# A change to a kernel

A Trainium2 kernel in raw Bass. Each change is traced through the code before it is run; then its result is given, and at the end why.

## The inputs

The reference program's inputs, by name, type and shape:

~~~text
L0_attn_x: float32 [16, 256, 128]
L0_attn_W_kv: float32 [128, 32]
L0_attn_g_kv: float32 [32]
L0_attn_W_kdec: float32 [32, 128]
L0_attn_W_vdec: float32 [32, 128]
L0_attn_W_q: float32 [128, 64]
L0_attn_W_qdec: float32 [64, 128]
L0_attn_W_krope: float32 [128, 512]
L0_attn_W_qrope: float32 [64, 512]
L0_attn_W_o: float32 [128, 128]
L0_ffn_router_w: float32 [128, 8]
L0_ffn_router_b: float32 [8]
L0_ffn_routed_w1: float32 [8, 128, 64]
L0_ffn_routed_w3: float32 [8, 128, 64]
L0_ffn_routed_w2: float32 [8, 64, 128]
L0_ffn_shared_w1: float32 [2, 128, 64]
L0_ffn_shared_w3: float32 [2, 128, 64]
L0_ffn_shared_w2: float32 [2, 64, 128]
L1_attn_Wq: float32 [128, 128]
L1_attn_Wk: float32 [128, 128]
L1_attn_Wv: float32 [128, 128]
L1_attn_Wo: float32 [128, 128]
L1_attn_rel_emb: float32 [32, 16]
L1_ffn_gate_w: float32 [8, 128]
L1_ffn_gate_b: float32 [8]
L1_ffn_w1: float32 [8, 512, 128]
L1_ffn_b1: float32 [8, 512]
L1_ffn_w2: float32 [8, 128, 512]
L1_ffn_b2: float32 [8, 128]
L2_attn_Wq: float32 [128, 256]
L2_attn_Wk: float32 [128, 256]
L2_attn_Wv: float32 [128, 256]
L2_attn_Wo: float32 [256, 128]
L2_ffn_gamma_light: float32 [128]
L2_ffn_wq_light: float32 [128, 512]
L2_ffn_wkv_light: float32 [128, 1024]
L2_ffn_wo_light: float32 [512, 128]
L2_ffn_q_routing_token: float32 [128]
L2_ffn_kv_routing_token: float32 [128]
L2_ffn_gamma_heavy: float32 [128]
L2_ffn_wq_heavy: float32 [128, 512]
L2_ffn_wkv_heavy: float32 [1024, 128]
L2_ffn_wo_heavy: float32 [512, 128]
L3_attn_Wqkv_w: float32 [3072, 128]
L3_attn_Wqkv_b: float32 [3072]
L3_attn_Wo_w: float32 [128, 1024]
L3_attn_Wo_b: float32 [128]
L3_attn_ghost: float32 [16]
L3_ffn_index_b: int32 [256]
L3_ffn_index_t: int32 [256]
L3_ffn_sw1: float32 [64, 128]
L3_ffn_sb1: float32 [64]
L3_ffn_sw2: float32 [64, 128]
L3_ffn_sb2: float32 [64]
L3_ffn_sw3: float32 [128, 64]
L3_ffn_sb3: float32 [128]
L3_ffn_s_ln_g: float32 [64]
L3_ffn_s_ln_b: float32 [64]
L3_ffn_sg_w: float32 [1, 128]
L3_ffn_sg_b: float32 [1]
L3_ffn_eg_w: float32 [8, 128]
L3_ffn_eg_b: float32 [8]
L3_ffn_exp_bias: float32 [8]
L3_ffn_ew1: float32 [8, 64, 128]
L3_ffn_eb1: float32 [8, 64]
L3_ffn_ew2: float32 [8, 64, 128]
L3_ffn_eb2: float32 [8, 64]
L3_ffn_ew3: float32 [8, 128, 64]
L3_ffn_eb3: float32 [8, 128]
L3_ffn_sel_ln_g: float32 [64]
L3_ffn_sel_ln_b: float32 [64]
~~~

## The kernel

This version passes the check below. Parts that the changes do not touch are left out, as marked.

~~~python
import math
from contextlib import ExitStack
import numpy as np
import concourse.bass as bass
from concourse import mybir
ALU = mybir.AluOpType
ACT = mybir.ActivationFunctionType
AX = mybir.AxisListType
F32 = mybir.dt.float32
U32 = mybir.dt.uint32
P = 128
BATCH, SEQ, DM = 16, 256, 128
TILES = BATCH * SEQ // P
# ... lines 14 to 16 left out
CREDIT = 1
BANK = 512
W_COLS = (5760, 8944)
def rope_tables(dim, heads_rows, content, scale, through=1.0):
# ... lines 21 to 25 left out
    one = np.concatenate([np.full((content, SEQ), through, np.float32), c], 0)
    two = np.concatenate([np.zeros((content, SEQ), np.float32), s], 0)
# ... lines 28 to 71 left out
    at, out, resident, staged = 0, {}, [], {}
# ... lines 73 to 81 left out
class Core:
    def __init__(self, nc, ctx, dram):
        self.nc, self.dram = nc, dram
        self.at, table, _ = shape_constants()
        self.X = ctx.enter_context(nc.sbuf_tensor("X", [P, TILES, DM], F32))
        self.XT = ctx.enter_context(nc.sbuf_tensor("XT", [P, (BATCH + 2) * SEQ], F32))
        self.cst = ctx.enter_context(nc.sbuf_tensor("cst", [P, table.shape[1]], F32))
        self.mv = ctx.enter_context(nc.sbuf_tensor("mv", [P, TILES, 2], F32))
        self.rstd = ctx.enter_context(nc.sbuf_tensor("rstd", [P, TILES], F32))
        self.W = [ctx.enter_context(nc.sbuf_tensor(f"W{i}", [P, W_COLS[i]], F32)) for i in range(2)]
        self.bank = [ctx.enter_context(nc.psum_tensor(f"bank{i}", [P, BANK], F32)) for i in range(8)]
        self.weights_in = [ctx.enter_context(nc.semaphore(f"weights_in{k}")) for k in range(8)]
        self.carried = ctx.enter_context(nc.semaphore("carried"))
        self.consts_in = ctx.enter_context(nc.semaphore("consts_in"))
    def const(self, name, rows=P):
        if name in STAGED:
            return weight(self, STAGED[name], name)[0:rows, :]
        a, n = self.at[name]
        return self.cst[0:rows, a:a + n]
def place_weights(items, region_cols):
    at, out = 0, {}
    for name, rows, cols in items:
        out[name] = (rows, at, cols)
        at += cols
# ... lines 106 to 112 stand in the diff
        ("l1_wv", 128, 128), ("l1_rel", 32, 16), ("l1_wo", 128, 256), ("rope8q", 128, 512), ("rope8k", 128, 512), ("bucket", 128, 383),
        ("future", 128, 383)],
# ... lines 115 to 130 left out
LAYOUT = {k: place_weights(v, W_COLS[k % 2]) for k, v in WEIGHTS.items()}
def weight(core, k, name):
    rows, at, cols = LAYOUT[k][name]
    return core.W[k % 2][0:rows, at:at + cols]
def load_weights(core, eng, k):
    for name, rows, cols in WEIGHTS[k]:
# ... lines 137 to 141 left out
        eng.dma_start(weight(core, k, name), src).then_inc(core.weights_in[k], 16)
# ... lines 143 to 162 left out
def normalize_stage(core, ctx, n, into=None, beside=None, next_weights=(), follow=None):
    nc, X, XT = core.nc, core.X, core.XT
    G = 4
    GROUPS = TILES // G
# ... lines 167 to 248 left out
class Epilogue:
    def __init__(self, wo):
        self.wo = wo
    def alloc(self, sb, B):
        pass
    def dve(self, dve, core, B, S, i, e, xt, y):
        dve.tensor_tensor(xt, y, xt, ALU.add).then_inc(S["residual"], 1)
def bias_setup_stage(core, ctx, bias):
# ... lines 257 to 262 left out
    with ExitStack() as mem:
        mem.callback(retire, core, credited)
        rows = mem.enter_context(nc.sbuf_tensor("bias_rows_sb", [16, 383], F32))
# ... lines 266 to 283 left out
        def _(sp):
            give_credit(sp, credited)
            sp.wait_ge(rows_out, 1 + CREDIT)
            sp.dma_start(scratch, rows[:, :]).then_inc(rows_stored, 16)
# ... lines 288 to 291 left out
        def _(act):
            for g in range(8):
                act.wait_ge(flip_mm, g + 1 + CREDIT)
                act.activation(bias[:, 2 * g:2 * g + 2, :].rearrange("p h c -> p (h c)"), core.bank[g % 2][:, :],
                               ACT.Copy).then_inc(flip_out, 1)
def opening_stage(core, ctx, F, rkv, next_weights=()):
    nc, X, XT, bank = core.nc, core.X, core.XT, core.bank
    G = 4
    GROUPS = TILES // G
# ... lines 301 to 303 left out
    with ExitStack() as mem:
        mem.callback(retire, core, credited)
        sb = lambda s, shape: mem.enter_context(nc.sbuf_tensor(f"open_{s}", shape, F32))
# ... lines 307 to 309 left out
        fold_in, gained, folded, folded_out = sem("fold_in"), sem("gained"), sem("folded"), sem("folded_out")
        turned, copied, latents, squared, summed = sem("turned"), sem("copied"), sem("latents"), sem("squared"), sem("summed")
# ... lines 312 to 319 stand in the diff
        ident = core.const("ident")
        block = mem.enter_context(nc.Block())
        @block.sync
        def _(sp):
            give_credit(sp, credited)
            sp.dma_start(core.cst[:, :], core.dram["consts"]).then_inc(core.consts_in, 16)
            for name in EARLY[0]:
                sp.dma_start(weight(core, 0, name), core.dram[name]).then_inc(fold_in, 16)
            x = core.dram["x"].rearrange("(t p) d -> p t d", p=P)
            for k in range(LOADS):
                part = slice(k * TILES // LOADS, (k + 1) * TILES // LOADS)
                sp.dma_start(X[:, part, :], x[:, part, :]).then_inc(x_loaded[k], 16)
            for k in next_weights:
                load_weights(core, sp, k)
# ... lines 334 to 342 stand in the diff
            pe.wait_ge(core.consts_in, 16)
            def multiply(h):
# ... lines 345 to 349 left out
            def sums(h):
                pe.wait_ge(squared, h + 1 + CREDIT)
                for k in range(4):
                    mm = pe.matmul(bank[2][:, 16 * h + 4 * k:16 * h + 4 * k + 4], squares[:, h, k * P:(k + 1) * P], means,
                                   start=True, stop=True)
# ... lines 355 to 362 stand in the diff
                if g == GROUPS // 2:
                    multiply(0)
                if g == GROUPS - 2:
# ... lines 366 to 369 left out
        def _(act):
            nc.scalar.preload_act_table_set("sqrt_and_others")
            for g in range(GROUPS):
                act.wait_ge(turned, g + 1 + CREDIT)
                act.activation(XT[:, g * BANK:(g + 1) * BANK], bank[g][:, :], ACT.Copy).then_inc(copied, 1)
                if g in (GROUPS // 2 + 1, GROUPS - 1):
                    h = g // (GROUPS - 1)
# ... lines 377 to 379 left out
            act.activation(std[:, :], rkv[:, 0:TILES], ACT.Sqrt).then_inc(std_ready, 1)
        @block.vector
        def _(dve):
            dve.wait_ge(credited[-1], CREDIT)
            dve.memset(XT[:, TOK:], 0.0)
            dve.memset(rkv[:, TILES:], 0.0)
            dve.wait_ge(fold_in, 16 * len(EARLY[0]) + CREDIT)
# ... lines 387 to 397 stand in the diff
            dve.tensor_scalar(rkv[:, 0:TILES].rearrange("p (h c k) -> p h c k", h=2, c=4),
                              bank[2][:, 0:TILES].rearrange("p (h k c) -> p h c k", h=2, k=4), 1e-6, None, ALU.add
                              ).then_inc(mean_ready, 1)
            dve.wait_ge(std_ready, 1 + CREDIT)
            dve.reciprocal(rkv[:, 0:TILES], std[:, :])
class Narrow:
    H = 16
    def __init__(self, dv, per, early, late, place, column, late_first=False):
        self.dv, self.per, self.place, self.column = dv, per, place, column
        self.blocks = self.H // (4 * per)
        self.cols = self.blocks * P
        early, late = [(0, heads, P) for heads in early], [(1, heads, SEQ) for heads in late]
        self.units = late + early if late_first else early + late
        self.late_first = late_first
        self.quads = len(self.units) // 4
        self.second = len(late if late_first else early) // 4
        self.at = {}
        for qt in range(2):
            order = [h for t, heads, kw in self.units if t == qt for h in heads]
            for n, h in enumerate(order):
                self.at[qt, h] = n
        self.slot = {}
        for h in range(self.H):
            block, group, k = column(h)
            self.slot[h] = (block * 4 + group) * per + k
# ... lines 423 to 427 left out
    def runs(self, u):
        qt, heads, kw = self.units[u]
        out = []
        for n, h in enumerate(heads):
            r0, rows, c, x = self.place(h)
# ... lines 433 to 440 left out
L0_HEADS = Narrow(
# ... lines 442 to 461 left out
    return sorted(range(hd.H), key=lambda h: hd.slot[h])
# ... lines 463 to 472 left out
def narrow_stage(core, ctx, n, hd, steps, epilogue, next_weights=(), head_bias=False, weights_of=None):
    nc, X, XT = core.nc, core.X, core.XT
    wk = n if weights_of is None else weights_of
    H, units, blocks, cols, per = hd.H, hd.units, hd.blocks, hd.cols, hd.per
    NQ = hd.quads
# ... lines 478 to 484 left out
    sb = lambda s, shape, dt=F32: mem.enter_context(nc.sbuf_tensor(f"a{n}_{s}", shape, dt))
    with mem:
        mem.callback(retire, core, credited)
        sbank, tbank, O, PRE = core.bank[0:4], core.bank[4:6], core.bank[6], core.bank[7]
        lanes = steps.lanes
        y_bank, d_bank = (0, 1) if lanes == 1 else (3, 1)
        YB, DB = sbank[y_bank], sbank[d_bank]
        LANE = [PRE, sbank[0]]
        FIRST = [PRE, O, tbank[0], tbank[1]]
        B = {}
        B["xs"] = [sb(f"xs{i}", [P, SEQ]) for i in range(2)]
# ... lines 496 to 503 left out
        on = sb("on", [P, cols])
        B["bias"] = sb("bias", [P, H, SEQ]) if head_bias else None
        S = {}
# ... lines 507 to 519 left out
        NS = steps.count
# ... lines 521 to 570 left out
        def _(pe):
            pe.wait_ge(core.weights_in[wk], loaded_count(wk))
            def scores(i, s):
                b, q = divmod(s, NQ)
                steps.wait_q_and_k(pe, S, 2 * i + b, q)
                if q == 0:
                    if isinstance(i, int) and i == 0 and s == 0:
                        pe.wait_ge(S["step_out0"], NS // lanes + CREDIT)
                pe.wait_ge(S["masked"], total(i, 2 * U, 4 * s) + CREDIT)
                if lanes == 2:
                    pe.wait_ge(S["step_out1"], total(i, NS, b * NS // 2 + NS // 2 + q * NS // NQ // 2) + CREDIT)
# ... lines 582 to 584 left out
                if steps.content:
                    for j in range(4):
                        qt, heads, kw = units[4 * q + j]
                        r0, rows, c, x = hd.place(heads[0])
# ... lines 589 to 591 left out
                for j, col, heads in [r for four in zip(*work, strict=True) for r in four]:
                    qt, all_heads, kw = units[4 * q + j]
                    r0, rows, c, x = hd.place(heads[0])
# ... lines 595 to 610 left out
            def values(i, s):
# ... lines 612 to 615 left out
                if q == 0:
                    per_lane = NS // lanes
                    pe.wait_ge(S[steps.out_of(NS - 1)], total(i, 2 * per_lane, (s // NQ + 1) * per_lane) + CREDIT)
# ... lines 619 to 631 left out
            def masks_done(i, s, j):
                pe.wait_ge(S["masked"], total(i, 2 * U, 4 * s + j + 1 if in_loop(i) else 0) + CREDIT)
# ... lines 634 to 648 left out
            def repeat_turn(i, s, e):
                masks_done(i, s, r_bank(e))
                pe.wait_ge(S["repeated"], 4 * i + e + 1 + CREDIT)
                pe.wait_ge(S["normed"], 4 * i + e + CREDIT)
                for k in range(blocks):
                    mm = pe.transpose(sbank[r_bank(e)][:, k * P:(k + 1) * P], rx[:, k * P:(k + 1) * P], ident)
# ... lines 655 to 669 stand in the diff
                for j in steps_at(s, place):
                    step(i, s // NQ + 1, j)
# ... lines 672 to 703 left out
        def _(dve):
# ... lines 705 to 731 left out
            def norm(i, e):
                dve.wait_ge(S["rep_turned"], 4 * i + e + 1 + CREDIT)
                dve.wait_ge(S["projected"], 4 * i + e + CREDIT)
                dve.tensor_tensor(on[:, :], osb[e % 2][:, :], sbank[r_bank(e)][:, 0:cols], ALU.mult).then_inc(S["normed"], 1)
# ... lines 736 to 755 left out
            def step(i, b, j, first=False):
                seq = 2 * i + b
                if steps.engine[j] == "dve":
                    dve.wait_ge(S["step_mm"], seq * NS + j + 1 + CREDIT)
# ... lines 760 to 879 left out
        def _(pool):
            def copy_x(i, b):
                seq = 2 * i + b
                pool.wait_ge(S["step_mm"], total(i, 2 * NS, (b - 1) * NS) + CREDIT)
                carry_waits(core, pool)
                steps.copy_x(pool, core, B, S, b % 2, seq)
                pool.tensor_copy(B["xs"][b % 2][:, :], XT[:, bass.ds(seq * SEQ, SEQ)]).then_inc(S["x_copied"], 1)
# ... lines 887 to 896 left out
            def repeat(i, e):
# ... lines 898 to 901 left out
                dst = bass.AP(whole.tensor, whole.offset, [list(whole.ap[0]), [32, 4 * blocks], [hd.dv, per], [1, hd.dv]])
                src = rden[:, :].rearrange("p (g k) -> p g k", k=per).unsqueeze(3).to_broadcast([P, 4 * blocks, per, hd.dv])
                pool.tensor_copy(dst, src).then_inc(S["repeated"], 1)
# ... lines 905 to 927 left out
class NarrowSteps:
    roped = False
    ropes = 0
    content = False
    lanes = 1
# ... lines 933 to 943 left out
    def count(self):
        return len(self.kinds)
    def out_of(self, j):
# ... lines 947 to 952 stand in the diff
        return pool.tensor_tensor(dst, src.to_broadcast([rows, n, SEQ]), mask.unsqueeze(2).to_broadcast([rows, n, SEQ]),
                                  ALU.mult)
class RotaryNarrow(NarrowSteps):
    roped = True
    ropes = 2
    def __init__(self, stage, hd):
        self.kinds = ["q", "k", "v"]
        self.engine = ["dve"] * 3
        self.stage, self.hd = stage, hd
# ... lines 962 to 964 left out
        B["kx"] = [sb(f"kx{i}", [P, 4, SEQ]) for i in range(2)]
        B["tt"] = [sb(f"tt{i}", [P, 2, SEQ]) for i in range(2)]
    def wait_q_and_k(self, pe, S, seq, q):
# ... lines 968 to 970 left out
        pe.wait_ge(S["rope_added"], 2 * (seq + 1) + CREDIT)
    def pe(self, pe, core, B, S, PRE, j, b, seq):
        w = lambda s: weight(core, self.stage, s)
        if self.kinds[j] in "qk":
            k = self.kinds[j]
            pe.matmul(PRE[:, 0:SEQ], w(f"l1_w{k}"), B["xs"][b][:, :], start=True, stop=True)
            return pe.matmul(PRE[:, SEQ:2 * SEQ], w(f"l1_w{k}rot"), B["xs"][b][:, :], start=True, stop=True)
        for t in range(2):
            mm = pe.matmul(PRE[:, t * P:(t + 1) * P], B["xs"][b][:, t * P:(t + 1) * P], w("l1_wv"), start=True, stop=True)
        return mm
    def dve(self, dve, core, B, S, PRE, j, b, seq):
        if self.kinds[j] in "qk":
            table = core.const("rope8" + self.kinds[j])
            return dve.tensor_tensor(B["tt"][j % 2][:, :, :].rearrange("p a b -> p (a b)"), PRE[:, :], table, ALU.mult)
        return dve.tensor_copy(own_columns(self.hd, B["v"][b], 0, 2),
                               PRE[:, 0:2 * P].rearrange("p (g k d) -> p g k d", k=self.hd.per, d=self.hd.dv))
    def pool(self, pool, core, B, S, j, b, seq):
        kind = self.kinds[j]
        if kind == "v":
            return
        pool.wait_ge(S[self.out_of(j)], self.nth_out(seq, j) + CREDIT)
        dst = B["q"][b] if kind == "q" else B["k"]
        tt = B["tt"][j % 2]
        if kind == "k":
            pool.wait_ge(S["k_ready"], seq + CREDIT)
        pool.tensor_tensor(dst[:, 0, :], tt[:, 0, :], tt[:, 1, :], ALU.add).then_inc(S["rope_added"], 1)
        if kind == "k":
            pool.wait_ge(S["rope_added"], 2 * seq + 2 + CREDIT)
            self.spread(pool, core, B["kx"][b][:, :, :], B["k"][:, 0:1, :], core.const("heads8"), P, 4
                        ).then_inc(S["k_ready"], 1)
class PlainNarrow(NarrowSteps):
    def __init__(self, stage, hd):
        self.kinds = ["q", "k", "v"]
        self.engine = ["act", "act", "dve"]
        self.stage, self.hd = stage, hd
# ... lines 1006 to 1008 left out
        B["kx"] = [sb(f"kx{i}", [P, 4, SEQ]) for i in range(2)]
    def wait_q_and_k(self, pe, S, seq, q):
# ... lines 1011 to 1013 left out
        pe.wait_ge(S[self.out_of(1)], self.nth_out(seq, 1) + CREDIT)
# ... lines 1015 to 1017 left out
    def pe(self, pe, core, B, S, PRE, j, b, seq):
        kind = self.kinds[j]
        w = weight(core, self.stage, "l2_w" + kind)
        for c in range(2):
            part = PRE[:, c * SEQ:(c + 1) * SEQ]
            if kind == "v":
                mm = pe.matmul(part, B["xs"][b][:, c * P:(c + 1) * P], w, start=True, stop=True)
            else:
                mm = pe.matmul(part, w[:, c * P:(c + 1) * P], B["xs"][b][:, :], start=True, stop=True)
        return mm
    def act(self, act, core, B, S, PRE, j, b, seq):
        q = self.kinds[j] == "q"
        dst = B["q"][b] if q else B["k"]
        return act.activation(dst[:, :, :].rearrange("p c t -> p (c t)"), PRE[:, :], ACT.Copy,
                              scale=-1.0 / math.sqrt(8.0) if q else 1.0)
    def dve(self, dve, core, B, S, PRE, j, b, seq):
        return dve.tensor_copy(own_columns(self.hd, B["v"][b], 0, 2), PRE[:, :].rearrange("p (g k d) -> p g k d", k=1, d=16))
    def pool(self, pool, core, B, S, j, b, seq):
        if self.kinds[j] != "k":
            return
        pool.wait_ge(S[self.out_of(j)], self.nth_out(seq, j) + CREDIT)
        for c in range(2):
            ins = self.spread(pool, core, B["kx"][b][:, 2 * c:2 * c + 2, :], B["k"][:, c:c + 1, :], core.const("heads16"), P, 2)
        ins.then_inc(S["k_ready"], 1)
class LatentNarrow(NarrowSteps):
    roped = True
# ... lines 1044 to 1053 stand in the diff
        B["qc"] = [sb(f"qc{i}", [P, SEQ]) for i in range(2)]
        B["kc"] = [sb(f"kc{i}", [P, 4, SEQ]) for i in range(2)]
# ... lines 1056 to 1062 stand in the diff
    def copy_x(self, pool, core, B, S, b, seq):
        two = [P, 2, P]
        pool.tensor_tensor(B["rms_diagonal"][b][:, :, :], over(core.const("ident"), two, 1),
                           over(self.rkv[:, bass.ds(seq * 2, 2)], two, 2), ALU.mult).then_inc(S["diagonal"], 1)
# ... lines 1067 to 1103 stand in the diff
                                        PRE[:, t * P:(t + 1) * P].rearrange("p (g k d) -> p g k d", k=2, d=8),
                                        self.rkv[:, bass.ds(seq * 2 + t, 1)], None, ALU.mult)
            return ins
        return dve.tensor_tensor(B["tt"][self.rank(j) % 2][:, :, :].rearrange("p a b -> p (a b)"), PRE[:, :],
                                 core.const("rope32" + kind), ALU.mult)
    def pool(self, pool, core, B, S, j, b, seq):
        kind = self.kinds[j]
        if kind == "ck":
            pool.wait_ge(S[self.out_of(j)], self.nth_out(seq, j) + CREDIT)
            self.spread(pool, core, B["kc"][b][:, :, :], B["ck"][:, 0:1, :], core.const("heads8"), P, 4).then_inc(S["k_ready"], 1)
        if kind in "qk":
            pool.wait_ge(S[self.out_of(j)], self.nth_out(seq, j) + CREDIT)
            tt = B["tt"][self.rank(j) % 2]
            dst = B["q"][b] if kind == "q" else B["kx"][b]
            pool.tensor_tensor(dst[:, self.chunk(j), :], tt[:, 0, :], tt[:, 1, :], ALU.add).then_inc(S["rope_added"], 1)
def l1_attention(core, ctx, next_weights=()):
    narrow_stage(core, ctx, 2, L1_HEADS, RotaryNarrow(2, L1_HEADS), Epilogue(weight(core, 2, "l1_wo")),
                 next_weights=next_weights, head_bias=True)
def l2_attention(core, ctx, next_weights=()):
    narrow_stage(core, ctx, 4, L2_HEADS, PlainNarrow(4, L2_HEADS), Epilogue(weight(core, 4, "l2_wo")),
                 next_weights=next_weights)
def l0_attention(core, ctx, first_weights=(), next_weights=()):
# ... lines 1126 to 1134 stand in the diff
def group_moments(dve, core, B, G, sems):
    stats, aggregated, kept = sems
# ... lines 1137 to 1153 left out
class TokenProducts:
    BANKS = ((0, 2), (1, 3))
    def __init__(self, core, w):
        self.core, self.w = core, w
    def alloc(self, sb, sem):
        self.rows = sb("rows", [P, 2, BANK])
        self.rows_mm, self.rows_out, self.products = sem("rows_mm"), sem("rows_out"), sem("products")
    def multiply(self, pe, h):
        bank = self.core.bank[self.BANKS[h][0]]
# ... lines 1163 to 1166 left out
    def copy_out(self, act, h):
        act.wait_ge(self.rows_mm, h + 1 + CREDIT)
        act.activation(self.rows[:, h, :], self.core.bank[self.BANKS[h][0]][:, :], ACT.Copy).then_inc(self.rows_out, 1)
# ... lines 1170 to 1177 left out
class Gates:
    def __init__(self, core, stage, w, b):
        self.core, self.stage, self.w, self.b = core, stage, weight(core, stage, w), weight(core, stage, b)
        self.products = TokenProducts(core, self.w)
    def alloc(self, sb, sem):
        self.lg, self.eq, self.one, self.two, self.rest = [sb(s, SHE) for s in ("lg", "eq", "one", "two", "rest")]
# ... lines 1184 to 1202 left out
class L0Gates(Gates):
    def __init__(self, core, rows, rows_stored):
        super().__init__(core, 1, "l0_rw", "l0_rb")
        self.rows, self.rows_stored = rows, rows_stored
# ... lines 1207 to 1216 left out
    def pe(self, pe):
        pe.wait_ge(self.ready, 1 + CREDIT)
        for h in range(2):
            mm = pe.transpose(self.core.bank[1][:, h * P:(h + 1) * P], flat(self.gates)[:, h * P:(h + 1) * P],
                              self.core.const("ident"))
        mm.then_inc(self.turned, 1)
# ... lines 1223 to 1245 left out
class L1Gates(Gates):
    def __init__(self, core, moved, R, x_sorted, blanked, scattered):
        super().__init__(core, 3, "l1_gw", "l1_gb")
        self.moved, self.R, self.x_sorted, self.blanked, self.scattered = moved, R, x_sorted, blanked, scattered
    def alloc(self, sb, sem):
        super().alloc(sb, sem)
        self.ex, self.sc, self.win, self.gate, self.sums, self.pos, self.full = [
            sb(s, SHE) for s in ("ex", "sc", "win", "gate", "sums", "pos", "full")]
        self.tiles, self.start, self.shift = [sb(s, [P, 8]) for s in ("tiles", "start", "shift")]
# ... lines 1255 to 1257 left out
    def const(self, name):
        return weight(self.core, 3, name)
    def sync(self, sp):
        pass
    def pe(self, pe):
        pe.wait_ge(self.ready, 1 + CREDIT)
        pe.matmul(self.core.bank[1][:, 0:TILES * 8], self.const("l1_upto"), flat(self.win), start=True, stop=True)
        pe.matmul(self.core.bank[2][:, 0:TILES * 8], self.const("l1_ones"), flat(self.win), start=True, stop=True
                  ).then_inc(self.counted, 1)
# ... lines 1267 to 1282 left out
        lg, sc, one, two, win, pos = self.lg, self.sc, self.one, self.two, self.win, self.pos
# ... lines 1284 to 1324 left out
def l0_ffn(core, ctx, first_weights=(), next_weights=()):
# ... lines 1326 to 1328 left out
    with ExitStack() as mem:
# ... lines 1330 to 1332 left out
        normalize_stage(core, ctx, 1, next_weights=first_weights, follow=L0Gates(core, gate_rows, rows_stored))
        mem.callback(retire, core, credited)
        sb = lambda s, shape, dt=F32: mem.enter_context(nc.sbuf_tensor(f"f0_{s}", shape, dt))
# ... lines 1336 to 1340 left out
        B = {"stat": sb("stat", [P, 4, 6]), "mv": sb("mv", [P, 4, 2])}
# ... lines 1342 to 1346 left out
        bank = core.bank
# ... lines 1348 to 1399 left out
        def _(dve):
            with dve.Fori(0, 4) as i:
                for g in range(2):
                    for p in range(PAIRS):
# ... lines 1404 to 1406 left out
                        dst = prod[u % 2][:, :] if p < 4 else hid[g][:, p, :]
# ... lines 1408 to 1423 left out
def l1_ffn(core, ctx, next_weights=(), later_weights=()):
    nc, X, XT = core.nc, core.X, core.XT
    NT = SORTED
    GROUPS = NT // 4
    ROWS = NT * P
    x_sorted = nc.dram_tensor("x_sorted", (ROWS, ROW), F32, kind="Internal").ap()
    y_rows = nc.dram_tensor("y_rows", (TOK + ROWS, DM), F32, kind="Internal").ap()
    with ExitStack() as outer:
# ... lines 1432 to 1436 left out
        R = {"expert": osb("expert", [P, NT], mybir.dt.int32), "place": osb("place", [P, TILES], U32)}
# ... lines 1438 to 1442 left out
        normalize_stage(core, ctx, 3, next_weights=next_weights, into=moved, beside=blank,
                        follow=L1Gates(core, moved, R, x_sorted, blanked, scattered))
        credited = []
        sem = lambda s: new_sem(core, ctx, f"f1_{s}", credited)
        with ExitStack() as mem:
# ... lines 1448 to 1480 left out
            def _(sp):
# ... lines 1482 to 1484 left out
                def load(G):
                    rows = x_sorted[G * BANK:(G + 1) * BANK, :].rearrange("(t p) d -> p t d", p=P)
# ... lines 1487 to 1503 left out
                for g in range(TILES // 4):
                    rows = y_rows[g * BANK:(g + 1) * BANK, :].rearrange("(t p) d -> p t d", p=P)
# ... lines 1506 to 1621 left out
SELT = NSEL // P
def l3_ffn(core, ctx):
# ... lines 1624 to 1627 left out
    ROWS = HF + 1 + 8
    w = lambda s: weight(core, 7, s)
    ident, bank = core.const("ident"), core.bank
# ... lines 1631 to 1634 left out
        sb = lambda s, shape, dt=F32: mem.enter_context(nc.sbuf_tensor(f"f3_{s}", shape, dt))
# ... lines 1636 to 1641 left out
        folded = sb("folded", [ROWS, P])
# ... lines 1643 to 1647 left out
        NS = TILES + 2 * SELT
# ... lines 1649 to 1678 left out
        tiles = lambda g: slice(G4 * g, G4 * g + G4)
# ... lines 1680 to 1861 left out
                ins = dve.tensor_copy(num[:, k, SELT:C], w(name + "row").bitcast(mybir.dt.int32))
# ... lines 1863 to 1973 left out
NQ = 128
DESCENTS = 50
class Wide:
    def __init__(self, H, quads, parts, ends, ring, causal=False, queries=SEQ):
        self.H, self.quads, self.parts, self.ends, self.ring = H, quads, parts, ends, ring
        self.causal, self.queries = causal, queries
        self.chunks = H // 2
        self.places = 1 + max(place for quad in parts for _, _, place in quad)
# ... lines 1982 to 1997 left out
def wide_stage(core, ctx, n, hd, steps, epilogue, moments=True, next_weights=(), ghost=None, weights_of=None, beside=None):
    nc, X, XT = core.nc, core.X, core.XT
    wk = n if weights_of is None else weights_of
    NQ, NE = len(hd.quads), len(hd.ends)
    NB = hd.ring
    ROUNDS = BATCH // NB
    R, E = NB * NQ, NB * NE
    NS = steps.count
    halves = [(q, units, e, place) for q, quad in enumerate(hd.parts) for units, e, place in quad]
    NH = len(halves)
    before = [sum(len(quad) for quad in hd.parts[:q]) for q in range(NQ + 1)]
# ... lines 2009 to 2014 left out
    sb = lambda s, shape, dt=F32: mem.enter_context(nc.sbuf_tensor(f"a{n}_{s}", shape, dt))
# ... lines 2016 to 2018 left out
        FIRST = [sbank[2], sbank[3], obank[0], obank[1]]
        B = {}
        B["xs"] = [sb(f"xs{i}", [P, SEQ]) for i in range(2)]
# ... lines 2022 to 2028 left out
        on = [sb(f"on{i}", [P, hd.places * BANK]) for i in range(2)]
        zero = None if hd.causal else sb("zero", [P, SEQ])
        S = {}
# ... lines 2032 to 2036 left out
        tiles = 2 // NE
# ... lines 2038 to 2143 left out
            def masks_done(i, s, j):
                pe.wait_ge(S["masked"], total(i, 4 * R, 4 * s + j + 1 if in_loop(i) else 0) + CREDIT)
# ... lines 2146 to 2409 left out
                pool.tensor_copy(B["xs"][b % 2][:, :], XT[:, bass.ds(seq * SEQ, SEQ)]).then_inc(S["x_copied"], 1)
# ... lines 2411 to 2447 left out
    def __init__(self, stage, names, H, scale, biases=None, value_scale=None):
        self.stage, self.names, self.H, self.scale, self.biases, self.value_scale = stage, names, H, scale, biases, value_scale
        n = H // 4
        self.kinds = ["q"] * n + ["k"] * n + ["v"] * n
        self.engine = ["act"] * (2 * n) + ["dve"] * n
# ... lines 2453 to 2467 left out
    def out_of(self, j):
        return f"step_out{j % 2}"
    def nth_out(self, seq, j):
        return seq * (self.count // 2) + j // 2 + 1
    def nth(self, j):
        return j - self.kinds.index(self.kinds[j])
    def pe(self, pe, core, B, S, bank, j, b, seq):
        kind, r, xs = self.kinds[j], self.nth(j), B["xs"][b % 2]
        w = weight(core, self.stage, self.names["qkv".index(kind)])
        if kind == "v":
            t, part = divmod(r, self.H // 8)
            return pe.matmul(bank[:, :], xs[:, t * P:(t + 1) * P], w[:, part * BANK:(part + 1) * BANK], start=True, stop=True)
        for c in range(2):
            a = (2 * r + c) * P
            mm = pe.matmul(bank[:, c * SEQ:(c + 1) * SEQ], w[:, a:a + P], xs[:, :], start=True, stop=True)
        return mm
    def act(self, act, core, B, S, bank, j, b, seq):
        r, q = self.nth(j), self.kinds[j] == "q"
        dst = B["q" if q else "k"][b % 2]
# ... lines 2487 to 2498 left out
        dst = v[:, t, part * BANK:(part + 1) * BANK]
# ... lines 2500 to 2505 left out
class SelectedSteps(WideSteps):
    def __init__(self, stage, names, H, scale, value_scale, normed, rank):
        super().__init__(stage, names, H, scale, value_scale=value_scale)
        self.kinds = ["g", "q"] + ["k"] * 2 + ["v"] * 2
        self.engine = ["act"] * 4 + ["dve"] * 2
        self.normed, self.rank = normed, rank
# ... lines 2512 to 2524 left out
    def pe(self, pe, core, B, S, bank, j, b, seq):
        kind = self.kinds[j]
        if kind == "g":
            pe.wait_ge(S["onehot"], seq + 1 + CREDIT)
            for t in range(2):
                pe.transpose(bank[:, t * P:(t + 1) * P], B["onehot"][b % 2][:, t, :], core.const("ident"))
            for t in range(2):
                mm = pe.matmul(bank[:, 2 * P:3 * P], B["xtok"][b % 2][:, t, :],
                               B["onehot"][b % 2][:, t, :], start=(t == 0), stop=(t == 1))
            return mm
        if kind == "q":
            pe.wait_ge(S[self.out_of(0)], self.nth_out(seq, 0) + CREDIT)
            w = weight(core, self.stage, self.names[0])
            for c in range(4):
                mm = pe.matmul(bank[:, c * P:(c + 1) * P], w[:, c * P:(c + 1) * P], B["picked"][b % 4][:, 2 * P:3 * P],
                               start=True, stop=True)
            return mm
        return super().pe(pe, core, B, S, bank, j, b, seq)
# ... lines 2543 to 2549 left out
class WideEpilogue:
    scatters = False
    copies = ("act", "dve", "act", "dve")
    def __init__(self, wo, bo=None):
        self.wo, self.bo = wo, bo
# ... lines 2555 to 2571 left out
class UnitEpilogue(WideEpilogue):
    def __init__(self, wo, unit, factors):
        super().__init__(wo)
        self.unit, self.factors = unit, factors
# ... lines 2576 to 2578 left out
class ScatterEpilogue(WideEpilogue):
    scatters = True
    def __init__(self, wo, factors):
        super().__init__(wo)
        self.factors = factors
# ... lines 2584 to 2609 left out
def l3_attention(core, ctx, next_weights=()):
    steps = WideSteps(6, ("l3_wq", "l3_wk", "l3_wv"), 16, -1.0 / 8.0, biases=("l3_bq", "l3_bk", "l3_bv"))
    wide_stage(core, ctx, 6, L3_WIDE, steps, WideEpilogue(weight(core, 6, "l3_wo"), weight(core, 6, "l3_bo")),
               next_weights=next_weights, ghost="l3_ghost")
class Descent:
    PLACES = 4
    def __init__(self, core, mem):
        sb = lambda s, cols: mem.enter_context(core.nc.sbuf_tensor(f"d_{s}", [2 * BATCH, cols], F32))
        self.s, self.t, self.junk = sb("s", SEQ), sb("t", SEQ), sb("junk", SEQ)
        self.smax, self.na, self.nm, self.S, self.L = [sb(n, 1) for n in ("smax", "na", "nm", "S", "L")]
        self.logk = core.const("logk", 2 * BATCH)
        assert 4 * self.PLACES * (BATCH // 4 - 1) + 1 == DESCENTS - 1
# ... lines 2622 to 2647 left out
def routing_start(core, ctx, D, unit, length, next_weights=()):
    nc, X, XT, bank = core.nc, core.X, core.XT, core.bank
    G = 4
    GROUPS = TILES // G
    R = 2 * BATCH
# ... lines 2653 to 2657 left out
        sb = lambda s, shape: mem.enter_context(nc.sbuf_tensor(f"rs_{s}", shape, F32))
# ... lines 2659 to 2759 left out
def routing_finish(core, ctx, D, VS, SQ, rank, unit):
    nc, bank = core.nc, core.bank
    R = 2 * BATCH
# ... lines 2763 to 2766 left out
    with ExitStack() as mem:
        mem.callback(retire, core, credited)
        sb = lambda s, shape, dt=F32: mem.enter_context(nc.sbuf_tensor(f"r_{s}", shape, dt))
        sc, u, sel, ones, picked, place, row = [sb(n, [R, SEQ]) for n in (
            "sc", "u", "sel", "ones", "picked", "place", "row")]
# ... lines 2772 to 2805 left out
        def _(act):
# ... lines 2807 to 2813 left out
            act.activation(VS[:, 0:BATCH, :], by_row[:, BATCH:R, :], ACT.Copy).then_inc(turned_out, 1)
        @block.vector
        def _(dve):
# ... lines 2817 to 2838 left out
            dve.tensor_scalar(chosen[:, :], rank[:, 0:TILES], float(NQ), None, ALU.is_lt).then_inc(chosen_out, 1)
# ... lines 2840 to 2842 left out
def l2_ffn(core, ctx, first_weights=(), next_weights=()):
    with ExitStack() as mem:
        sb = lambda s, shape: mem.enter_context(core.nc.sbuf_tensor(s, shape, F32))
        VS, SQ = sb("VS", [P, BATCH + 1, 2]), sb("SQ", [P, TILES])
        unit, rank, length = sb("unit", [P, TILES + 4, DM]), sb("rank", [P, TILES + 4]), sb("length", [P, TILES])
# ... lines 2848 to 2878 left out
def half_swapped(a, H, d):
    return a.reshape(a.shape[0], H, 2, d // 2)[:, :, ::-1].reshape(a.shape)
# ... lines 2881 to 2883 left out
    return np.pad(w, ((0, 0), (0, 32 - w.shape[1])))
def lay_out(v):
# ... lines 2886 to 2896 stand in the diff
    for k in "13":
        w = np.concatenate([v[f"L0_ffn_routed_w{k}"], v[f"L0_ffn_shared_w{k}"]], 0)
        o[f"l0_w{k}"] = w.transpose(1, 0, 2).reshape(P, 640)
    o["l0_w2"] = chunked(np.concatenate([v["L0_ffn_routed_w2"], v["L0_ffn_shared_w2"]], 0).reshape(640, P))
    for k in "qk":
        o[f"l1_w{k}"] = v[f"L1_attn_W{k}"]
        o[f"l1_w{k}rot"] = half_swapped(v[f"L1_attn_W{k}"], 16, 8)
    o["l1_wv"], o["l1_rel"] = in_value_order(L1_HEADS, v["L1_attn_Wv"]), v["L1_attn_rel_emb"]
    o["l1_wo"] = in_output_rows(L1_HEADS, v["L1_attn_Wo"])
    o["l1_gw"], o["l1_gb"] = column_group(v["L1_ffn_gate_w"].T), v["L1_ffn_gate_b"].reshape(1, 8)
# ... lines 2907 to 2947 left out
    fold = np.eye(73, dtype=np.float32)
# ... lines 2949 to 2964 left out
def kernel(**inputs):
# ... lines 2966 to 2974 left out
    for name, a in arrays.items():
        a = np.ascontiguousarray(a)
        given["in_" + name] = a
        dram[name] = nc.dram_tensor("in_" + name, a.shape, mybir.dt.from_np(a.dtype), kind="ExternalInput").ap()
    dram["out"] = nc.dram_tensor("out_x", (TOK, DM), F32, kind="ExternalOutput").ap()
# ... lines 2980 to 2982 left out
~~~

## The check

Each version is built for the chip and then run in the instruction-level simulator with its race detector on. The run must end, and the outputs must be finite and agree with the reference within bounds. A version can fail by a data race, a semaphore race, a deadlock, NaN or inf, wrong values, a read of memory that it has not written, or a refusal by the build. The simulator fills memory that was never written with NaN and refuses most reads of bytes that still belong to an earlier tile.

## Change 1, to the kernel above

~~~diff
--- before.py
+++ after.py
@@ -106,7 +106,7 @@
     assert at <= region_cols, (at, region_cols)
     return out
 WEIGHTS = {
-    0: [("l0_kv", 128, 36), ("l0_fold", 64, 1665), ("l0_wkrope", 128, 512), ("l0_wkrot", 128, 512),
+    0: [("l0_kv", 128, 36), ("l0_fold", 64, 641), ("l0_wqq", 128, 128), ("l0_wqr", 128, 512), ("l0_wkrope", 128, 512), ("l0_wkrot", 128, 512),
         ("l0_wo", 128, 256), ("rope32q", 128, 512), ("rope32k", 128, 512), ("ones", 128, 128)],
     1: [("l0_rw", 128, 32), ("l0_rb", 128, 8), ("l0_w1", 128, 640), ("l0_w3", 128, 640), ("l0_w2", 128, 640)],
     2: [("l1_wq", 128, 128), ("l1_wqrot", 128, 128), ("l1_wk", 128, 128), ("l1_wkrot", 128, 128),
@@ -312,8 +312,8 @@
         mean_ready, std_ready = sem("mean_ready"), sem("std_ready")
         sem("credits")
         all_fold, at, fold = weight(core, 0, "l0_fold"), 0, {}
-        for name, rows, cols in (("wqT", 64, 128), ("wqall", 64, 640), ("wqrot", 64, 512), ("wkvT", 32, 128), ("wkdec", 32, 128),
-                                 ("wvdec", 32, 128), ("gkv", 32, 1)):
+        for name, rows, cols in (("wqT", 64, 128), ("wqdec", 64, 128), ("wkvT", 32, 128), ("wkdec", 32, 128), ("wvdec", 32, 128),
+                                 ("gkv", 32, 1)):
             fold[name] = all_fold[0:rows, at:at + cols]
             at += cols
         wkv, means = weight(core, 0, "l0_kv")[:, 0:32], weight(core, 0, "l0_kv")[:, 32:36]
@@ -334,9 +334,7 @@
         @block.tensor
         def _(pe):
             pe.wait_ge(fold_in, 16 * len(EARLY[0]) + CREDIT)
-            pe.matmul(bank[5][:, :], fold["wqT"], fold["wqall"][:, P:], start=True, stop=True).then_inc(folded, 1)
-            pe.matmul(bank[6][:, :], fold["wqT"], fold["wqrot"], start=True, stop=True).then_inc(folded, 1)
-            pe.matmul(bank[7][:, 0:P], fold["wqT"], fold["wqall"][:, 0:P], start=True, stop=True)
+            pe.matmul(bank[7][:, 0:P], fold["wqT"], fold["wqdec"], start=True, stop=True)
             pe.wait_ge(gained, 2 + CREDIT)
             pe.matmul(bank[7][:, P:2 * P], fold["wkvT"], kdec[:, :], start=True, stop=True)
             pe.matmul(bank[7][:, 2 * P:3 * P], fold["wkvT"], vdec[:, :], start=True, stop=True).then_inc(folded, 1)
@@ -355,8 +353,8 @@
                 mm.then_inc(summed, 1)
             for g in range(GROUPS):
                 pe.wait_ge(x_loaded[g * LOADS // GROUPS], 16 + CREDIT)
-                if g >= 5:
-                    pe.wait_ge(folded_out, g - 4 + CREDIT)
+                if g == GROUPS - 1:
+                    pe.wait_ge(folded_out, 1 + CREDIT)
                 for t in range(G):
                     mm = pe.transpose(bank[g][:, t * P:(t + 1) * P], X[:, g * G + t, :], ident)
                 mm.then_inc(turned, 1)
@@ -387,11 +385,7 @@
             dve.tensor_scalar(kdec[:, :], fold["wkdec"], fold["gkv"], None, ALU.mult).then_inc(gained, 1)
             dve.tensor_scalar(vdec[:, :], fold["wvdec"], fold["gkv"], None, ALU.mult).then_inc(gained, 1)
             dve.wait_ge(folded, 1 + CREDIT)
-            dve.tensor_copy(F["q"][:, P:], bank[5][:, :]).then_inc(folded_out, 1)
-            dve.wait_ge(folded, 2 + CREDIT)
-            dve.tensor_copy(F["qrot"][:, :], bank[6][:, :]).then_inc(folded_out, 1)
-            dve.wait_ge(folded, 3 + CREDIT)
-            dve.tensor_copy(F["q"][:, 0:P], bank[7][:, 0:P])
+            dve.tensor_copy(F["qc"][:, :], bank[7][:, 0:P])
             dve.tensor_copy(F["kc"][:, :], bank[7][:, P:2 * P])
             dve.tensor_copy(F["v"][:, :], bank[7][:, 2 * P:3 * P]).then_inc(folded_out, 1)
             dve.wait_ge(summed, 2 + CREDIT)
@@ -655,15 +649,21 @@
                 mm.then_inc(S["rep_turned"], 1)
             def step(i, b, j, first=False):
                 seq = 2 * i + b
-                if not first:
-                    pe.wait_ge(S[steps.out_of(j)], steps.nth_out(seq, j) - 1 + CREDIT)
-                    if j % lanes:
-                        masks_done(i, b * NQ - NQ + j * NQ // NS, 0)
-                elif j >= len(FIRST):
-                    pe.wait_ge(S[steps.out_of(j)], steps.nth_out(0, j - len(FIRST)) + CREDIT)
+                together = steps.together(j)
+                for k in together:
+                    if not first:
+                        pe.wait_ge(S[steps.out_of(k)], steps.nth_out(seq, k) - 1 + CREDIT)
+                        if k % lanes:
+                            masks_done(i, b * NQ - NQ + k * NQ // NS, 0)
+                    elif k >= len(FIRST):
+                        pe.wait_ge(S[steps.out_of(k)], steps.nth_out(0, k - len(FIRST)) + CREDIT)
                 if j == 0:
                     pe.wait_ge(S["x_copied"], seq + 1 + CREDIT)
-                steps.pe(pe, core, B, S, FIRST[j % len(FIRST)] if first else LANE[j % lanes], j, b % 2, seq).then_inc(S["step_mm"], 1)
+                banks = [FIRST[k % len(FIRST)] if first else LANE[k % lanes] for k in together]
+                if len(together) == 2:
+                    steps.pair(pe, B, S, banks, j, b % 2, seq).then_inc(S["step_mm"], 2)
+                elif together:
+                    steps.pe(pe, core, B, S, banks[0], j, b % 2, seq).then_inc(S["step_mm"], 1)
             for j in range(NS):
                 step(0, 0, j, True)
             def steps_in(i, s, place):
@@ -947,6 +947,8 @@
         return f"step_out{j % self.lanes}"
     def nth_out(self, seq, j):
         return seq * (self.count // self.lanes) + j // self.lanes + 1
+    def together(self, j):
+        return [j]
     def rank(self, j):
         return sum(1 for k in self.kinds[:j] if k in "qk")
     def spread(self, pool, core, dst, src, mask, rows, n):
@@ -1044,10 +1046,10 @@
     ropes = 8
     content = True
     lanes = 2
-    def __init__(self, hd, rkv, F):
-        self.kinds = ["rms", "cq", "ck"] + ["q", "q", "k", "k"] * 2 + ["v"]
-        self.engine = ["act", "act", "dve"] + ["dve"] * 9
-        self.hd, self.rkv, self.F = hd, rkv, F
+    def __init__(self, hd, rkv, F, wqr):
+        self.kinds = ["rms", "cq", "q", "q", "ck", "k", "q", "q", "k", "k", "k", "v"]
+        self.engine = ["act", "act"] + ["dve"] * 10
+        self.hd, self.rkv, self.F, self.wqr = hd, rkv, F, wqr
     def alloc(self, sb, sem, B, S):
         B["q"] = [sb(f"q{i}", [P, 4, SEQ]) for i in range(2)]
         B["kx"] = [sb(f"k{i}", [P, 4, SEQ]) for i in range(2)]
@@ -1056,7 +1058,7 @@
         B["ck"] = sb("ck", [P, 1, SEQ])
         B["tt"] = [sb(f"tt{i}", [P, 2, SEQ]) for i in range(2)]
         B["rms_diagonal"] = [sb(f"rms_diagonal{i}", [P, 2, P]) for i in range(2)]
-        B["rms"] = [sb(f"rms{i}", [P, SEQ]) for i in range(2)]
+        B["rms_latent"] = [sb(f"rms_latent{i}", [P, 2, SEQ]) for i in range(2)]
         S["diagonal"] = sem("diagonal")
     def chunk(self, j):
         return self.kinds[:j].count(self.kinds[j])
@@ -1067,37 +1069,46 @@
     def wait_q_and_k(self, pe, S, seq, q):
         if q == 0:
             pe.wait_ge(S["k_ready"], seq + 1 + CREDIT)
-            pe.wait_ge(S["rope_added"], 8 * seq + 4 + CREDIT)
+            pe.wait_ge(S["rope_added"], 8 * seq + 6 + CREDIT)
             pe.wait_ge(S[self.out_of(1)], self.nth_out(seq, 1) + CREDIT)
         if q == 1:
             pe.wait_ge(S["rope_added"], 8 * seq + 8 + CREDIT)
+    def together(self, j):
+        if self.kinds[j] != "q":
+            return [j]
+        return [j, j + 1] if self.chunk(j) % 2 == 0 else []
     def pe(self, pe, core, B, S, PRE, j, b, seq):
         kind, F, xs = self.kinds[j], self.F, B["xs"][b]
         if kind == "rms":
+            pe.matmul(PRE[:, SEQ:2 * SEQ], weight(core, 0, "l0_wqq"), xs[:, :], start=True, stop=True)
             pe.wait_ge(S["diagonal"], seq + 1 + CREDIT)
             return pe.matmul(PRE[:, 0:SEQ], core.const("ones"), B["rms_diagonal"][b][:, :, :], start=True, stop=True)
         if kind in ("cq", "ck"):
-            w = F["q"][:, 0:P] if kind == "cq" else F["kc"][:, :]
-            return pe.matmul(PRE[:, 0:SEQ], w, xs[:, :], start=True, stop=True)
+            return pe.matmul(PRE[:, 0:SEQ], F["qc" if kind == "cq" else "kc"][:, :], xs[:, :], start=True, stop=True)
         if kind == "v":
             for t in range(2):
                 mm = pe.matmul(PRE[:, t * P:(t + 1) * P], xs[:, t * P:(t + 1) * P], F["v"][:, :], start=True, stop=True)
             return mm
         c = self.chunk(j) * P
-        w = F["q"][:, P + c:P + c + P] if kind == "q" else weight(core, 0, "l0_wkrope")[:, c:c + P]
-        rot = F["qrot"][:, c:c + P] if kind == "q" else weight(core, 0, "l0_wkrot")[:, c:c + P]
-        pe.matmul(PRE[:, 0:SEQ], w, xs[:, :], start=True, stop=True)
-        return pe.matmul(PRE[:, SEQ:2 * SEQ], rot, xs[:, :], start=True, stop=True)
+        pe.matmul(PRE[:, 0:SEQ], weight(core, 0, "l0_wkrope")[:, c:c + P], xs[:, :], start=True, stop=True)
+        return pe.matmul(PRE[:, SEQ:2 * SEQ], weight(core, 0, "l0_wkrot")[:, c:c + P], xs[:, :], start=True, stop=True)
+    def pair(self, pe, B, S, banks, j, b, seq):
+        pe.wait_ge(S[self.out_of(0)], self.nth_out(seq, 0) + CREDIT)
+        for upper, k in ((0, 0), (1, 1), (1, 0), (0, 1)):
+            c, rows = self.chunk(j + k) * P, slice(64 * upper, 64 * upper + 64)
+            mm = pe.matmul(banks[k][:, upper * SEQ:(upper + 1) * SEQ], self.wqr[rows, c:c + P], B["rms_latent"][b][rows, 1, :],
+                           start=True, stop=True)
+        return mm
     def act(self, act, core, B, S, PRE, j, b, seq):
         if self.kinds[j] == "rms":
-            return act.activation(B["rms"][b][:, :], PRE[:, 0:SEQ], ACT.Copy)
+            return act.activation(B["rms_latent"][b][:, :, :].rearrange("p a t -> p (a t)"), PRE[:, :], ACT.Copy)
         return act.activation(B["qc"][b][:, :], PRE[:, 0:SEQ], ACT.Copy, scale=-1.0 / math.sqrt(40.0))
     def dve(self, dve, core, B, S, PRE, j, b, seq):
         kind = self.kinds[j]
         if kind == "ck":
             dve.wait_ge(S[self.out_of(0)], self.nth_out(seq, 0) + CREDIT)
             dve.wait_ge(S["k_ready"], seq + CREDIT)
-            return dve.tensor_tensor(B["ck"][:, 0, :], PRE[:, 0:SEQ], B["rms"][b][:, :], ALU.mult)
+            return dve.tensor_tensor(B["ck"][:, 0, :], PRE[:, 0:SEQ], B["rms_latent"][b][:, 0, :], ALU.mult)
         if kind == "v":
             for t in range(2):
                 ins = dve.tensor_scalar(own_columns(self.hd, B["v"][b], t, 1),
@@ -1126,9 +1137,9 @@
     with ExitStack() as mem:
         rkv = mem.enter_context(core.nc.sbuf_tensor("rkv", [P, TILES + 4], F32))
         F = {s: mem.enter_context(core.nc.sbuf_tensor(f"folded_{s}", [P, n], F32))
-             for s, n in (("q", 640), ("qrot", 512), ("kc", P), ("v", P))}
+             for s, n in (("qc", P), ("kc", P), ("v", P))}
         opening_stage(core, ctx, F, rkv, next_weights=first_weights)
-        narrow_stage(core, ctx, 0, L0_HEADS, LatentNarrow(L0_HEADS, rkv, F), Epilogue(weight(core, 0, "l0_wo")),
+        narrow_stage(core, ctx, 0, L0_HEADS, LatentNarrow(L0_HEADS, rkv, F, weight(core, 0, "l0_wqr")), Epilogue(weight(core, 0, "l0_wo")),
                      next_weights=next_weights)
 def over(ap, shape, axis):
     return ap.unsqueeze(axis).to_broadcast(shape)
@@ -2886,11 +2897,13 @@
     o = {}
     content = lambda w: w.reshape(-1, 4, 4, 8).transpose(0, 2, 1, 3).reshape(-1, P)
     qr, kr = v["L0_attn_W_qrope"], v["L0_attn_W_krope"]
-    fold = [v["L0_attn_W_q"].T, content(v["L0_attn_W_qdec"]), qr, half_swapped(qr, 16, 32), v["L0_attn_W_kv"].T,
+    fold = [v["L0_attn_W_q"].T, content(v["L0_attn_W_qdec"]), v["L0_attn_W_kv"].T,
             content(v["L0_attn_W_kdec"]), in_value_order(L0_HEADS, v["L0_attn_W_vdec"]), v["L0_attn_g_kv"].reshape(32, 1)]
     o["l0_fold"] = np.concatenate([np.pad(a, ((0, 64 - a.shape[0]), (0, 0))) for a in fold], 1)
     means = np.repeat(np.eye(4, dtype=np.float32), 32, 0) / np.float32(32)
     o["l0_kv"] = np.concatenate([v["L0_attn_W_kv"], means], 1)
+    o["l0_wqq"] = np.concatenate([v["L0_attn_W_q"], v["L0_attn_W_q"]], 1)
+    o["l0_wqr"] = np.concatenate([qr, half_swapped(qr, 16, 32)], 0)
     o["l0_wkrope"], o["l0_wkrot"] = kr, half_swapped(kr, 16, 32)
     o["l0_wo"] = in_output_rows(L0_HEADS, v["L0_attn_W_o"])
     o["l0_rw"], o["l0_rb"] = column_group(v["L0_ffn_router_w"]), v["L0_ffn_router_b"].reshape(1, 8)
~~~

### Trace

1. Hunks in order.
   - `WEIGHTS[0]`: `l0_fold` shrinks from 1665 to 641 columns; `l0_wqq` (128x128) and `l0_wqr` (128x512) enter region W0.
   - Opening slices: `wqall` and `wqrot` go, `wqdec` arrives.
   - Opening PE: two matmuls into banks 5 and 6 go.
   - Opening transposes: the `folded_out` wait remains only at g = 7.
   - Opening DVE: two copies go, and `F["qc"]` is written.
   - `step` on PE: handles a list `together`; a pair adds 2 to `step_mm`.
   - `NarrowSteps.together`: default `[j]`.
   - `LatentNarrow`: new kinds order, `rms_latent`, a new `rope_added` threshold for quad 0, `together`, `pair`, and new `pe`, `act`, `dve` bodies.
   - `l0_attention`: new F and `wqr`. `lay_out`: new arrays.

2. Layout. The fold list in `lay_out` has widths 128+128+128+128+128+1 = 641, in the order wqT, wqdec, wkvT, wkdec, wvdec, gkv, matching the slices. W0 now holds 36+641+128+512+512+512+256+512+512+128 = 3749 of 5760 columns. F loses 1024 columns and `rms_latent` adds 512, so SBUF use falls. `l0_wqq` is two 64-wide copies side by side, 128x128. `l0_wqr` stacks two 64x512 blocks, 128x512.

3. Are the new weights present before their first read? They are loaded by `load_weights` onto `weights_in[0]`, and the stage's PE body opens with `pe.wait_ge(core.weights_in[wk], loaded_count(wk))`. The contents of EARLY and the count function are left out, but neither new name is used in the opening stage.

4. Opening counts. `folded` now rises once, on the vdec matmul; the first two bank 7 matmuls precede it on PE. The Trainium skill's TensorE page says matmuls complete in program order, so `dve.wait_ge(folded, 1 + CREDIT)` covers all three column ranges. `folded_out` rises once, on the last DVE copy. At g = 7 PE waits for 1 before transposing into bank 7. For g = 5 and 6 the removed waits protected banks 5 and 6 from fold reads; those matmuls and copies are gone too. `gained` does not depend on PE, so there is no cycle. DVE completion across the two unsignalled copies rests on queue order: all three read bank 7 and the last carries the increment on a strict FIFO engine, as before.

5. Step indices. The kinds are 0 rms, 1 cq, 2 q, 3 q, 4 ck, 5 k, 6 q, 7 q, 8 k, 9 k, 10 k, 11 v: 12, the earlier count. Engines are 2 + 10 = 12. q chunks 0..3 sit at 2, 3, 6, 7, so `together(2)=[2,3]`, `together(3)=[]`, `together(6)=[6,7]`, `together(7)=[]`. k chunks 0..3 sit at 5, 8, 9, 10.

6. `step_mm`. After steps 0 and 1 it stands at 12*seq+2; the pair raises it to +4, ck to +5, k to +6, the second pair to +8, and v reaches +12. The DVE wait for j = 2 is +3 and for j = 3 is +4, both met by the same increment, which sits on the last of four in-order matmuls. Totals per sequence stay 12, so `copy_x`'s total still matches.

7. Banks in the first sequence. Pair (2,3) uses FIRST[2], FIRST[3] (tbank 0 and 1). Pair (6,7) reuses them and waits `step_out0 >= 2+CREDIT` (steps 0, 2) and `step_out1 >= 2+CREDIT` (steps 1, 3): the right readers.

8. Banks later. LANE is PRE for even and sbank[0] for odd steps. At seq = 5, pair (2,3) waits `step_out0` for 5*6+2-1 = 31 (step 0 read) and `step_out1` for 31 (step 1 read). Pair (6,7) waits 33 on both, meaning steps 4 and 5. All are steps PE has issued.

9. Could `masks_done` move a wait ahead of its scores? `k * NQ // NS` for k = 2, 3 and 6, 7 must agree. The L0 head table is left out. The old thresholds (4 ropes for quad 0, 8 for quad 1) fit two late quads plus one early, so NQ = 3, giving 0, 0 and 2*4//4-style values 6*3//12 = 1, 7*3//12 = 1. Under that reading the pair asks for the quad its j already belongs to, and scores' `q*NS//NQ//2` = 2, 4 counts steps 1, 3 and then 5, 7. The exact places inside a quad are left out; the pair needs step 1 or 5 slightly sooner than before, both earlier on their own engines.

10. Row tiles. The order is (rows 0, bank A), (rows 64, bank B), (rows 64, bank A), (rows 0, bank B). Can two row tiles write one bank at once, which the Trainium skill's PSUM page lists as a collision? The first two may overlap but use different banks. The third shares its array rows with the second, so it follows the second's streaming; the first, started no later and equally long (256 columns), is through. The third and fourth overlap on banks A and B; the fourth follows the third in start order, hence follows the second as well. The order keeps same-bank writers apart, though no semaphore does. How strictly the detector models this is not printed.

11. Operand legality. lhsT is `wqr[rows, c:c+P]`, 64 x 128; rhs is `rms_latent[b][rows, 1, :]`, 64 x 256. Both start at partition 0 or 64. The output is 128 x 256 fp32, half a bank. Each half is one matmul with `start=True`, so clearing the other half's bits does no damage.

12. `rms_latent`. PE writes PRE[:, 256:512] with wqq and PRE[:, 0:256] with the diagonal product; `x_copied` is waited before either. ACT copies all 512 columns and raises `step_out0`; `pair` waits `nth_out(seq, 0)`, and ck on DVE waits the same. Can ACT overwrite buffer b of seq-2 too soon? Its wait for `step_mm` 12*seq+1 follows both older pairs on PE, and step 0's matmul waited `step_out0` = 6*seq, after the older ck read.

13. Values. Old: q = (W_q·qr)ᵀx. New: rows 0..63 give qrᵀ(W_qᵀx) in columns 0..255; rows 64..127 hold the same latent and the half-swapped weight, giving the rotated half in 256..511. The rope table multiplies the same layout. cq uses W_q·wqdec as before.

14. `rope_added`. Pool order is q0, q1, k0, q2, q3, k1, k2, k3. Chunks 0 and 1 of q and k are complete at 6, hence `8 * seq + 6`; quad 1 waits 8. `tt` alternates by rank 0..7 in that same order; the DVE wait for it is left out.

15. Semaphore ordering between ACT and DVE on `step_out0/1`: indices 0 and 1 remain ACT, the rest DVE. Step 2 on DVE now follows the pair, which waited for step 0; step 3 versus step 1 in the first sequence has the relation it had (DVE behind ACT step 0). Any further wait is in left-out lines, and no printed line loosens it.

16. Weighing. No certain fault appears. The riskiest new access is the pair's two row tiles in shared banks, closed by the order `((0, 0), (1, 1), (1, 0), (0, 1))`; next are the earlier lane waits, closed by per-k `nth_out(seq, k) - 1`. The forecast is a pass, with residual doubt on the detector's row-tile rule and unseen step places.

Verdict before the run: it passes the check (chance of passing: 77 in 100).

### Result

The version failed with a data race.

~~~text
PsumBankConflict: PSUM bank conflict (core 0): PE WRITE(bank4) and the earlier PE WRITE(bank4) both use PSUM bank 4, partitions 0-31, and nothing orders them: the earlier instruction is PE instruction #55 and engine PE is only synchronized with PE instructions through #53. PSUM collision: two Tensor Engine matmuls from different row tiles (stationary operands at SBUF partitions 0 and 64, tiling mode 64x128) write the same PSUM bank quadrant (partitions 0-127 and 0-127) without ordering. The PE array runs different row tiles of one tiling mode concurrently; on trn2 this is NRT error 1004 (PSUM_COLLISION) at 4 or more fp32 columns per matmul and silently wrong sums at 1-2 columns.
Prior Instruction I-268 :  PE Matmult wait:S[a0_step_out0]>=2 out=[dt.float32@bank4_set:[[512, 128], [1, 256]]] in=[dt.float32@a0_rms_latent0_set+256:[[512, 64], [1, 256]], dt.float32@W0_set+805:[[5760, 64], [1, 128]]] start_tensor_calc=True stop_tensor_calc=True tile_size=(64, 128) tile_position=(0, 0) 
Current Instruction I-270 :  PE Matmult out=[dt.float32@bank4_set+256:[[512, 128], [1, 256]]] in=[dt.float32@a0_rms_latent0_set+33024:[[512, 64], [1, 256]], dt.float32@W0_set+369445:[[5760, 64], [1, 128]]] start_tensor_calc=True stop_tensor_calc=True tile_size=(64, 128) tile_position=(64, 0) 
~~~

## Trying a fix

I-268 and I-270 are the first and third matmuls of `pair` for steps 2 and 3 of the first sequence. Both write bank 4, which is `FIRST[2]`, from SBUF rows 0 and 64. The order `((0, 0), (1, 1), (1, 0), (0, 1))` separates them by one matmul, but queue order does not order different row tiles of one tiling mode that write one bank quadrant, so step 10 drew a false conclusion. I-268 is PE #55; its wait `step_out0 >= 2` reaches back only through #53, the second `rms` matmul. The fourth matmul repeats the slip against the second in the other bank. A repair must make PE wait for the completion of the first two before the third. `step_mm` cannot carry that count, since DVE would read a half-written bank, so the fix gives it a semaphore of its own.

~~~diff
--- before.py
+++ after.py
@@ -1061,4 +1061,5 @@
         B["rms_latent"] = [sb(f"rms_latent{i}", [P, 2, SEQ]) for i in range(2)]
         S["diagonal"] = sem("diagonal")
+        S["half_paired"] = sem("half_paired")
     def chunk(self, j):
         return self.kinds[:j].count(self.kinds[j])
@@ -1096,4 +1097,7 @@
         pe.wait_ge(S[self.out_of(0)], self.nth_out(seq, 0) + CREDIT)
         for upper, k in ((0, 0), (1, 1), (1, 0), (0, 1)):
+            if (upper, k) == (1, 0):
+                mm.then_inc(S["half_paired"], 1)
+                pe.wait_ge(S["half_paired"], 2 * seq + self.chunk(j) // 2 + 1 + CREDIT)
             c, rows = self.chunk(j + k) * P, slice(64 * upper, 64 * upper + 64)
             mm = pe.matmul(banks[k][:, upper * SEQ:(upper + 1) * SEQ], self.wqr[rows, c:c + P], B["rms_latent"][b][rows, 1, :],
~~~

The second matmul raises `half_paired`, and matmuls complete in order, so the wait covers both earlier writes before either bank receives its other row tile. Two pairs per sequence give counts `2 * seq + 1` and `2 * seq + 2`, plus `CREDIT`; PE alone increments and then waits, so no cycle arises. Risks are one more semaphore against the 256 on the core, of which some are reserved, and the unseen step places, where an earlier `masks_done` wait for the odd lane could still deadlock. A pass is likelier. Chance of passing: 76 in 100.

The patched version passed the check.

The pass confirms that the wait on `half_paired` orders both second writes behind both first writes; the patched version was not run on a chip. It cures the fault and gives up letting the third matmul follow the second at once. "A repair must make PE wait" is too strong: a bank per row tile would also do. "PE alone increments" leaves out the initial credit, which left-out lines hand out. The masking risk did not show.

## Why change 1 failed

The deciding rule is on the Trainium skill's PSUM page: different row tiles may not write one bank at the same time, and software must synchronize them. Before the change, both matmuls of a `q` step contracted over all 128 rows, so there was one row tile.

Row tiles of one tiling mode that write one bank quadrant at the same time collide on a chip. Whether the matmul between the first and the third always keeps them apart was not tried there, so harm here is unclear.

The trace in hindsight. Step 10 reached the right pair and closed it wrongly: "The order keeps same-bank writers apart, though no semaphore does." It inferred from equal streaming lengths that the first matmul is through before the third writes. In-order start and completion of matmuls does not stop row tiles from overlapping. The four tuples with `banks[k]`, and no wait inside the loop, showed two row tiles per bank before the run. Step 16 calls the same access closed by the order, which is false for the same reason.

Step 9 derived NQ = 3 from the `rope_added` thresholds although the L0 head table is left out; its quad arithmetic is a guess and closes nothing. Step 4's reliance on DVE queue order for the two unsignalled bank 7 copies is not at fault: the kernel before the change has the same pattern, the patched version leaves those lines alone, and both passed. The layout sum (3749), the `step_mm` totals and the bank reuse thresholds recount correctly.

To carry over. When matmuls contract over fewer than 128 rows from different start partitions, as here over 64 rows from partitions 0 and 64, list the row tile and PSUM bank of each matmul. If two row tiles of one tiling mode write one bank quadrant, require real synchronization or separate banks, and do not accept an interleaved issue order as proof.
